# A change to a kernel

A Trainium2 kernel in Tile for eight cores. Each change is traced through the code before it is run; then its result is given, and at the end why.

## The inputs

From the reference program:

~~~python
kernel_name = 'mk_prb_d1_jaxref_r4_7df91a'
_drawn_inputs = setup_float32
def setup_float32(seed: int=0):
    np.random.seed(seed)
    _w = jnp.asarray
    def _L0_attn_setup():
        import math
        import jax, jax.numpy as jnp
        import numpy as np
        IN_F, OUT_F, HID = (1024, 1024, 1024)
        WINDOW, STRIPES = (6, 3)
        def make_sparse_mask(n_in=IN_F, n_out=OUT_F, window=WINDOW, stripes=STRIPES):
            m = np.zeros((n_in, n_out), dtype=np.float32)
            stride = int(math.sqrt(n_in))
            for k in range(stripes):
                ps = stride * k
                for i in range(0, n_in, window):
                    m[ps + i:ps + i + window, i:i + window] = 1.0
            mb = m.astype(bool)
            return jnp.asarray((mb | mb.T).astype(np.float32))
        key = jax.random.key(0)
        k1, k2, k3, k4 = jax.random.split(key, 4)
        scale = 1.0 / math.sqrt(IN_F)
        x = jax.random.normal(k1, (8, 192, IN_F), dtype=jnp.float32)
        w1 = jax.random.normal(k2, (HID, IN_F), dtype=jnp.float32) * scale
        w2 = jax.random.normal(k3, (OUT_F, HID), dtype=jnp.float32) * scale
        b2 = jax.random.normal(k4, (OUT_F,), dtype=jnp.float32) * scale
        return {'x': x, 'w1': w1, 'w2': w2, 'b2': b2, 'sparse_mask': make_sparse_mask()}
    _L0_attn_in = _L0_attn_setup()
    def _L0_ffn_setup():
        import jax, jax.numpy as jnp
        import numpy as np
        E4M3_MAX = 448.0
        E5M2_MAX = 57344.0
        EPS = 1e-12
        IN_FEATURES = 1024
        OUT_FEATURES = 1024
        BATCH, SEQ = (1, 512)
        def _amax_to_scale(amax, fp8_max):
            return fp8_max / jnp.maximum(amax, EPS)
        def _to_fp8_saturated(t, fp8_max, fp8_dtype):
            return jnp.clip(t, -fp8_max, fp8_max).astype(fp8_dtype)
        key = jax.random.key(0)
        kx, kw, kb = jax.random.split(key, 3)
        x = jax.random.normal(kx, (BATCH, SEQ, IN_FEATURES), dtype=jnp.float32)
        weight = jax.random.normal(kw, (OUT_FEATURES, IN_FEATURES), dtype=jnp.float32) * 0.02
        bias = jax.random.normal(kb, (OUT_FEATURES,), dtype=jnp.float32) * 0.02
        return {'x': x, 'weight': weight, 'bias': bias}
    _L0_ffn_in = _L0_ffn_setup()
    _d = {'L0_attn_x': _L0_attn_in['x'], 'L0_attn_w1': _L0_attn_in['w1'], 'L0_attn_w2': _L0_attn_in['w2'], 'L0_attn_b2': _L0_attn_in['b2'], 'L0_attn_sparse_mask': _L0_attn_in['sparse_mask'], 'L0_ffn_weight': _L0_ffn_in['weight'], 'L0_ffn_bias': _L0_ffn_in['bias']}
    _x0 = _d['L0_attn_x']
    _d['L0_attn_x'] = jax.random.normal(jax.random.fold_in(jax.random.key(0), 1), (8, 512, 1024), dtype=_x0.dtype)
    del _x0
    return _d
def setup_float32(seed=0):
    import zlib
    import numpy as np
    out = dict(_drawn_inputs(seed))
    spreads = {}
    factors = {'L0_attn_b2': 4.58, 'L0_ffn_bias': 3.428}
    for name, (base, spread) in spreads.items():
        noise = np.random.default_rng([zlib.crc32(name.encode()), seed]).standard_normal(out[name].shape)
        drawn = base * np.exp(spread * noise) if base else spread * noise
        out[name] = jnp.asarray(drawn.astype(out[name].dtype))
    for name, factor in factors.items():
        out[name] = (out[name] * factor).astype(out[name].dtype)
    return out
def setup_inputs():
    return {k: jnp.asarray(v).astype(jnp.bfloat16) for k, v in setup_float32(0).items()}
~~~

## The kernel

This version passes the check below.

~~~python
from concourse import bass, mybir
from concourse.libnrt import PhysicalAddress, get_dma_mask_from_physical, logical_to_physical_core_id
from concourse.masks import make_identity
F32 = mybir.dt.float32
BF = mybir.dt.bfloat16
ALU = mybir.AluOpType
ACT = mybir.ActivationFunctionType
AX = mybir.AxisListType
CORES = ("core_a", "core_b", "hbm")
C_X = float(2**21 + 1)
C_W = float(2**20 + 1)
def input_shard_spec():
    return {
        "L0_attn_x": (CORES, None, None),
        "L0_attn_w1": (None, "core_a"),
        "L0_attn_sparse_mask": ("core_a", None),
    }
def kernel(tc, ins, outs):
    nc = tc.nc
    x_d, w1_d, w2_d = ins["L0_attn_x"], ins["L0_attn_w1"], ins["L0_attn_w2"]
    b2_d, mask_d = ins["L0_attn_b2"], ins["L0_attn_sparse_mask"]
    fw_d, fb_d = ins["L0_ffn_weight"], ins["L0_ffn_bias"]
    out_d = outs[0]
    groups = [[(i, n0 + h, 256) for h in (0, 256)]
              for i, n0 in ((0, 0), (1, 0), (2, 0), (0, 512), (3, 0), (1, 512), (2, 512))]
    groups += [[(3, 512, 256)], [(3, 768, 256)]]
    pieces = [piece for group in groups for piece in group]
    last = [(3, 768, 128), (3, 896, 128)]
    with (
        tc.sbuf_pool(name="const", bufs=1) as cp,
        tc.sbuf_pool(name="work", bufs=2) as wp,
        tc.psum_pool(name="ptp", bufs=2) as ptp,
        tc.psum_pool(name="pacc", bufs=1) as pacc,
        tc.manual_schedule(),
    ):
        fw = cp.tile([128, 1024], BF, name="fw")
        x = [cp.tile([128, 1024], BF, name=f"x{i}") for i in range(4)]
        w2 = cp.tile([128, 2, 1024], BF, name="w2")
        w1 = [cp.tile([128, 2, 512], BF, name=f"w1_{k}") for k in range(4)]
        mask = cp.tile([128, 4, 2, 128], BF, name="mask")
        fbB = cp.tile([128, 1024], BF, name="fbB")
        b2B = cp.tile([128, 1024], BF, name="b2B")
        attn_mine = {(0, m): cp.tile([128, 2, 128], BF, name=f"attn_mine0{m}") for m in range(2)}
        attn_all = {(0, m): cp.tile([128, 8, 2, 128], BF, name=f"attn_all0{m}") for m in range(2)}
        attn_mine1 = cp.tile([128, 4, 128], BF, name="attn_mine1")
        attn_all1 = cp.tile([128, 8, 4, 128], BF, name="attn_all1")
        fwT = cp.tile([128, 2, 8, 64], BF, name="fwT")
        fwT_abs = cp.tile([128, 2, 8, 64], BF, name="fwT_abs")
        wqT_mine = [cp.tile([128, 8, 64], BF, name=f"wqT_mine{c}") for c in range(2)]
        wqT_all = {(0, m): cp.tile([128, 8, 4, 64], BF, name=f"wqT_all0{m}") for m in range(2)}
        wqT_all1 = cp.tile([128, 8, 8, 64], BF, name="wqT_all1")
        wm_mine = cp.tile([128, 1], F32, name="wm_mine")
        wm_all = cp.tile([128, 8, 1], F32, name="wm_all")
        xm_mine = cp.tile([128, 1], F32, name="xm_mine")
        xm_all = cp.tile([128, 8, 1], F32, name="xm_all")
        o = [cp.tile([128, n], BF, name=f"o{j}") for j, (_, _, n) in enumerate(pieces)]
        o_all = [cp.tile([128, 7, n], BF, name=f"o_all{j}") for j, (_, _, n) in enumerate(pieces)]
        bank = [pacc.tile([128, 512], F32, name=f"bank{n}") for n in range(6)]
        b2row = cp.tile([1, 1024], BF, name="b2row")
        w1v = w1_d[:, :].rearrange("(k p) s -> p k s", p=128)
        maskv = mask_d[:, :].rearrange("(i p) t -> p i t", p=128)
        def load_x(eng, i):
            eng.dma_start(out=x[i][:], in_=x_d[0, i * 128 : (i + 1) * 128, :])
        def load_w1(eng, k):
            eng.dma_start(out=w1[k][:], in_=w1v[:, 2 * k : 2 * k + 2, :])
        def load_w2(c):
            nc.sync.dma_start(out=w2[:, c, :], in_=w2_d[bass.ds(quarter * 128 + c * 512, 128), :])
        def load_mask(c):
            nc.sync.dma_start(out=mask[:, :, c, :], in_=maskv[:, :, bass.ds(quarter * 128 + c * 512, 128)])
        load_x(nc.sync, 0)
        load_x(nc.scalar, 1)
        load_w1(nc.scalar, 0)
        pid = nc.sync.partition_id()
        quarter = pid % 4
        load_w2(0)
        load_w1(nc.sync, 1)
        load_w1(nc.scalar, 2)
        nc.scalar.dma_start(out=b2row[:], in_=b2_d[:].rearrange("(o t) -> o t", o=1))
        load_w1(nc.sync, 3)
        load_mask(0)
        load_w2(1)
        for c in range(2):
            nc.sync.dma_start(out=fw[c * 64 : (c + 1) * 64, :], in_=fw_d[bass.ds(pid * 64 + c * 512, 64), :])
        load_x(nc.sync, 2)
        load_x(nc.sync, 3)
        warm = cp.tile([128, 512], BF, name="warm")
        nc.vector.memset(warm[:], 0.0)
        dummy = cp.tile([128, 8], BF, name="dummy")
        nc.scalar.activation(out=dummy[:], in_=warm[:, 0:8], func=ACT.Gelu)
        ident = cp.tile([128, 128], F32, name="ident")
        identb = cp.tile([128, 128], BF, name="identb")
        make_identity(nc, ident[:])
        nc.vector.tensor_copy(out=identb[:], in_=ident[:])
        ones = cp.tile([1, 128], F32, name="ones")
        nc.vector.memset(ones[:], 1.0)
        onesb = cp.tile([1, 128], BF, name="onesb")
        nc.vector.memset(onesb[:], 1.0)
        eps = cp.tile([128, 1], F32, name="eps")
        nc.vector.memset(eps[:], 1e-5)
        mhalf = cp.tile([128, 4], F32, name="mhalf")
        nc.vector.memset(mhalf[:], -0.5)
        def pe_warm(count):
            for n in range(count):
                nc.tensor.matmul(bank[(5, 1, 2)[n % 3]][:], warm[:, 0:128], warm[:], start=True, stop=True)
        stats = cp.tile([128, 4, 2, 6], F32, name="stats")
        mv = [cp.tile([128, 2], F32, name=f"mv{i}") for i in range(4)]
        rstd_t = cp.tile([128, 4], F32, name="rstd_t")
        nm_t = cp.tile([128, 4], F32, name="nm_t")
        rstd = [rstd_t[:, i : i + 1] for i in range(4)]
        nm = [nm_t[:, i : i + 1] for i in range(4)]
        nmr_t = cp.tile([128, 4], F32, name="nmr_t")
        nmr = [nmr_t[:, i : i + 1] for i in range(4)]
        ss_t = cp.tile([128, 4], F32, name="ss_t")
        xhi = cp.tile([128, 4], F32, name="xhi")
        xlo = cp.tile([128, 4], F32, name="xlo")
        g = [cp.tile([128, 2, 512], BF, name=f"g{i}") for i in range(4)]
        xnT = [cp.tile([128, 8, 128], BF, name=f"xnT{i}") for i in range(4)]
        xqT = [cp.tile([128, 8, 128], BF, name=f"xqT{i}") for i in range(4)]
        def partition_max(col, dst, n):
            p = bank[5][:, n * 128 : (n + 1) * 128]
            nc.tensor.matmul(p, col.to_broadcast([128, 128]), ident[:], start=False, stop=True, skip_group_check=True)
            nc.vector.tensor_reduce(out=dst, in_=p, axis=AX.X, op=ALU.max)
        def global_scale(all_, limit, name):
            m = cp.tile([128, 1], F32, name=name + "_m")
            nc.vector.tensor_reduce(out=m[:], in_=all_[:, :, 0], axis=AX.X, op=ALU.max)
            sc = cp.tile([128, 2], F32, name=name + "_s")
            nc.vector.tensor_scalar(out=sc[:, 1:2], in0=m[:], scalar1=1e-12, scalar2=1.0 / limit,
                                    op0=ALU.max, op1=ALU.mult)
            nc.vector.reciprocal(out=sc[:, 0:1], in_=sc[:, 1:2])
            return sc
        def rstd_ops(i):
            nc.gpsimd.tensor_tensor(out=rstd[i], in0=rstd[i], in1=mhalf[:, 0:1], op=ALU.pow)
            nc.gpsimd.tensor_tensor(out=nmr[i], in0=nm[i], in1=rstd[i], op=ALU.mult)
        def bn_half(i, h):
            nc.vector.bn_stats(out=stats[:, i, h, :], in_=x[i][:, h * 512 : (h + 1) * 512])
        def bn(i):
            bn_half(i, 0)
            bn_half(i, 1)
            bn_end(i)
        def bn_end(i):
            nc.vector.bn_aggr(out=mv[i][:], in_=stats[:, i, :, :])
            nc.vector.tensor_scalar(out=rstd[i], in0=mv[i][:, 1:2], scalar1=eps[:], scalar2=None, op0=ALU.add)
            nc.vector.tensor_scalar(out=nm[i], in0=mv[i][:, 0:1], scalar1=-1.0, scalar2=None, op0=ALU.mult)
            rstd_ops(i)
        def act_mean(i):
            nc.scalar.activation(out=fbB[:], in_=x[i][:], func=ACT.Identity, scale=-1.0 / 1024.0, accum_out=nm[i])
        def dve_mean(i):
            nc.vector.tensor_scalar(out=junk[0], in0=x[i][:], scalar1=-1.0 / 1024.0, scalar2=None, op0=ALU.mult, op1=ALU.add,
                                    accum_out=nm[i])
        def act_square(i):
            nc.scalar.activation(out=fbB[:], in_=x[i][:], func=ACT.Square, bias=nm[i], accum_out=ss_t[:, i : i + 1])
        def act_stats_end(lo, hi):
            nc.gpsimd.tensor_scalar(out=rstd_t[:, lo:hi], in0=ss_t[:, lo:hi], scalar1=1.0 / 1024.0, scalar2=eps[:],
                                    op0=ALU.mult, op1=ALU.add)
            nc.gpsimd.tensor_tensor(out=rstd_t[:, lo:hi], in0=rstd_t[:, lo:hi], in1=mhalf[:, lo:hi], op=ALU.pow)
            nc.gpsimd.tensor_tensor(out=nmr_t[:, lo:hi], in0=nm_t[:, lo:hi], in1=rstd_t[:, lo:hi], op=ALU.mult)
        junk = [xqT[i][:].rearrange("p k n -> p (k n)") for i in (1, 2, 3)]
        junk = [xqT[i][:].rearrange("p k n -> p (k n)") for i in (1, 2, 3)]
        def extreme(i, op, out):
            nc.vector.tensor_scalar(out=out, in0=x[i][:], scalar1=1.0, scalar2=None, op0=ALU.mult, op1=op,
                                    accum_out=(xhi if op == ALU.max else xlo)[:, i : i + 1])
        def centered_amax():
            nc.vector.tensor_tensor(out=xhi[:], in0=xhi[:], in1=nm_t[:], op=ALU.add)
            nc.vector.scalar_tensor_tensor(out=xlo[:], in0=xlo[:], scalar=-1.0, in1=nm_t[:], op0=ALU.mult, op1=ALU.subtract)
            nc.vector.tensor_tensor(out=xhi[:], in0=xhi[:], in1=xlo[:], op=ALU.max)
        def row_amax():
            xcol = cp.tile([128, 1], F32, name="xcol")
            nc.vector.tensor_tensor_reduce(out=xlo[:], in0=xhi[:], in1=rstd_t[:], scale=1.0, scalar=0.0, op0=ALU.mult,
                                           op1=ALU.max, accum_out=xcol[:])
            return xcol
        xn = {}
        def normalize(i):
            xn[i] = wp.tile([128, 1024], BF, name="xn", bufs=2)
            nc.gpsimd.tensor_scalar(out=xn[i][:], in0=x[i][:], scalar1=rstd[i], scalar2=nmr[i],
                                    op0=ALU.mult, op1=ALU.add)
        def normalize_act(i):
            xn[i] = wp.tile([128, 1024], BF, name="xn", bufs=2)
            nc.scalar.activation(out=xn[i][:], in_=x[i][:], func=ACT.Identity, scale=rstd[i], bias=nmr[i])
        def transposes(src):
            p = ptp.tile([128, 8, 128], BF, name="tp")
            for k in range(8):
                nc.tensor.transpose(p[:, k, :], src[:, k * 128 : (k + 1) * 128], identb[:])
            return p
        def transpose8(src, dst):
            p = transposes(src)
            nc.scalar.copy(out=dst, in_=p[:])
        with tc.collective(
            replica_groups=[list(range(8))],
            shared_outs=[t[:] for t in [*attn_all.values(), *wqT_all.values(), attn_all1, wqT_all1, wm_all, xm_all, *o_all]],
            sems=8 + len(pieces),
        ) as cc:
            s_wm, s_xm = cc.sems[:2]
            s_attn, s_wq = cc.sems[2:5], cc.sems[5:8]
            s_o = cc.sems[8:]
            def bcast(dst, src, sem):
                inc = cc.remote_dma_broadcast_einops(dst, src, remote_sem=sem, repeat="R p f -> S p R f")
                cc.wait_inc(sem, inc, acquire=[dst])
            pe_warm(12)
            bn(0)
            normalize(0)
            extreme(0, ALU.max, junk[0])
            extreme(0, ALU.min, junk[1])
            w2T = cp.tile([128, 2, 8, 128], BF, name="w2T")
            p = transposes(w2[:, 0, :])
            for h in range(2):
                nc.scalar.copy(out=w2T[:, 0, 4 * h : 4 * h + 4, :], in_=p[:, 4 * h : 4 * h + 4, :])
            nc.tensor.matmul(bank[0][:], onesb[:], b2row[:, 0:512], start=True, stop=True)
            transpose8(xn[0], xnT[0][:])
            for i in (1, 2):
                nc.scalar.copy(out=bank[i][:], in_=bank[0][:])
            bn(1)
            normalize(1)
            extreme(1, ALU.max, junk[2])
            extreme(1, ALU.min, junk[0])
            KS = [0, 1, 4, 5, 2, 3, 6, 7]
            def attn_mm(c, ks):
                def mm(i, k):
                    nc.tensor.matmul(bank[3 + c][:, i * 128 : i * 128 + 128],
                                     w1[k // 2][:, k % 2, i * 128 : (i + 1) * 128],
                                     w2T[:, c, k, :], start=(k == KS[0] and i == 0), stop=(k == KS[-1] and i == 3))
                for k in ks:
                    for i in range(4):
                        mm(i, k)
            def attn_mask(m):
                nc.vector.tensor_tensor(out=attn_mine[0, m][:], op=ALU.mult, in1=mask[:, 2 * m : 2 * m + 2, 0, :],
                                        in0=bank[3][:, m * 256 : m * 256 + 256].rearrange("p (h t) -> p h t", h=2))
            def attn_send(m):
                bcast(attn_all[0, m][:].rearrange("p r h t -> p r (h t)"),
                      attn_mine[0, m][:].rearrange("p h t -> p (h t)"), s_attn[m])
            def attn_rows(c, m, h, a, lo, hi):
                r = slice(a * 4 + lo // 128, a * 4 + hi // 128)
                return attn_all[0, m][:, r, h, :] if c == 0 else attn_all1[:, r, 2 * m + h, :]
            def wq_cols(c, m, r0, rn, k):
                return wqT_all[0, m][:, r0 : r0 + rn, k, :] if c == 0 else wqT_all1[:, r0 : r0 + rn, 4 * m + k, :]
            xb = [cp.tile([128, 2, 512], F32, name=f"xb{i}") for i in range(4)]
            def bias(i, c):
                cs = slice(c * 512, (c + 1) * 512)
                nc.gpsimd.tensor_tensor(out=xb[i][:, c, :], in0=x[i][:, cs], in1=fbB[:, cs], op=ALU.add)
            def y_pre(p, c, t0=0, t1=512):
                nc.scalar.copy(out=p[:, t0:t1], in_=b2B[:, c * 512 + t0 : c * 512 + t1])
            def y_part(p, i, c, lo, hi, t0=0, t1=512):
                for e in range(lo, hi):
                    m, a, h = e // 4, e // 2 % 2, e % 2
                    nc.tensor.matmul(p[:, t0:t1], xnT[i][:, 4 * a + 2 * m + h, :], attn_rows(c, m, h, a, t0, t1),
                                     start=False, stop=(e == 7), skip_group_check=True)
            def gelu(p, i, c, t0=0, t1=512):
                nc.scalar.activation(out=g[i][:, c, t0:t1], in_=p[:, t0:t1], func=ACT.Gelu)
            attn_mm(0, KS)
            for m in range(2):
                attn_mask(m)
                attn_send(m)
            nc.vector.memset(mask[:, 0, 1, 0:1], 0.0)
            load_mask(1)
            fw_abs = fwT_abs[:].rearrange("p c k n -> p (c k n)")
            nc.scalar.activation(out=fw_abs, in_=fw[:], func=ACT.Abs)
            p = transposes(w2[:, 1, :])
            nc.vector.tensor_copy(out=w2T[:, 1, :, :], in_=p[:])
            extreme(2, ALU.max, junk[1])
            wcol = cp.tile([128, 1], F32, name="wcol")
            nc.vector.tensor_scalar(out=junk[2], in0=fw_abs, scalar1=1.0, scalar2=None, op0=ALU.mult, op1=ALU.max,
                                    accum_out=wcol[:])
            act_mean(2)
            act_square(2)
            p = transposes(xn[1])
            attn_mm(1, KS[:5])
            dve_mean(3)
            act_square(3)
            nc.vector.tensor_copy(out=xnT[1][:], in_=p[:])
            partition_max(wcol[:], wm_mine[:], 0)
            bcast(wm_all[:], wm_mine[:], s_wm)
            attn_mm(1, KS[5:])
            extreme(2, ALU.min, junk[1])
            p = transposes(fw)
            extreme(3, ALU.max, junk[0])
            extreme(3, ALU.min, b2B[:])
            centered_amax()
            for dst, func in ((fwT, ACT.Copy), (fwT_abs, ACT.Abs)):
                nc.scalar.activation(out=dst[:].rearrange("p c k n -> p k c n"),
                                     in_=p[:].rearrange("p k (c n) -> p k c n", c=2), func=func)
            for row, dst in ((fb_d, fbB), (b2_d, b2B)):
                nc.sync.dma_start(out=dst[:], in_=row[:].rearrange("(o t) -> o t", o=1).to_broadcast([128, 1024]))
            act_stats_end(2, 4)
            y_part(bank[0], 0, 0, 0, 4)
            y_part(bank[1], 1, 0, 0, 4)
            xcol = row_amax()
            nc.vector.tensor_tensor(out=attn_mine1[:], in0=bank[4][:].rearrange("p (i t) -> p i t", i=4),
                                    in1=mask[:, :, 1, :], op=ALU.mult)
            y_part(bank[0], 0, 0, 4, 5)
            partition_max(xcol[:], xm_mine[:], 1)
            bcast(xm_all[:], xm_mine[:], s_xm)
            ws = global_scale(wm_all, 448.0, "ws")
            wsc = cp.tile([128, 1], F32, name="wsc")
            nc.vector.tensor_scalar(out=wsc[:], in0=ws[:, 0:1], scalar1=C_W, scalar2=None, op0=ALU.mult)
            bcast(attn_all1[:].rearrange("p r i t -> p r (i t)"), attn_mine1[:].rearrange("p i t -> p (i t)"), s_attn[2])
            normalize(3)
            normalize_act(2)
            big_w = [wp.tile([128, 512], F32, name=f"wbig{c}", bufs=1) for c in range(2)]
            low_w = [wp.tile([128, 512], F32, name=f"wlow{c}", bufs=1) for c in range(2)]
            def cols(t):
                return t.rearrange("p k n -> p (k n)")
            def quant_w_big(c):
                nc.vector.tensor_scalar(out=big_w[c][:], in0=cols(fwT_abs[:, c, :, :]), scalar1=wsc[:],
                                        scalar2=C_W * 2.0**-6, op0=ALU.mult, op1=ALU.max)
            def send_w0(m):
                bcast(wqT_all[0, m][:].rearrange("p r k n -> p r (k n)"),
                      wqT_mine[0][:, 4 * m : 4 * m + 4, :].rearrange("p k n -> p (k n)"), s_wq[m])
            y_part(bank[0], 0, 0, 5, 8)
            y_part(bank[1], 1, 0, 4, 5)
            val = wp.tile([128, 512], F32, name="wval", bufs=1)
            nc.scalar.activation(out=val[:], in_=cols(fwT[:, 1, :, :]), func=ACT.Copy, scale=ws[:, 0:1])
            quant_w_big(0)
            quant_w_big(1)
            nc.vector.scalar_tensor_tensor(out=low_w[0][:], in0=cols(fwT[:, 0, :, :]), scalar=ws[:, 0:1], in1=big_w[0][:],
                                           op0=ALU.mult, op1=ALU.subtract)
            nc.vector.tensor_tensor(out=cols(wqT_mine[0][:]), in0=big_w[0][:], in1=low_w[0][:], op=ALU.add)
            bias(0, 0)
            for m in range(2):
                send_w0(m)
            nc.gpsimd.tensor_tensor(out=low_w[1][:], in0=val[:], in1=big_w[1][:], op=ALU.subtract)
            nc.gpsimd.tensor_tensor(out=cols(wqT_mine[1][:]), in0=big_w[1][:], in1=low_w[1][:], op=ALU.add)
            bcast(wqT_all1[:].rearrange("p r k n -> p r (k n)"), wqT_mine[1][:].rearrange("p k n -> p (k n)"), s_wq[2])
            transpose8(xn[2], xnT[2][:])
            y_pre(bank[3], 0)
            y_part(bank[1], 1, 0, 5, 8)
            for i, c in ((1, 0), (2, 0), (0, 1), (3, 0), (1, 1), (2, 1), (3, 1)):
                bias(i, c)
            xs = global_scale(xm_all, 57344.0, "xs")
            xsc = cp.tile([128, 1], F32, name="xsc")
            nc.vector.tensor_scalar(out=xsc[:], in0=xs[:, 0:1], scalar1=C_X, scalar2=None, op0=ALU.mult)
            inv = cp.tile([128, 2], F32, name="inv")
            nc.vector.tensor_tensor(out=inv[:], in0=xs[:], in1=ws[:], op=ALU.mult)
            big_ = {}
            def quant_big(i):
                big_[i] = wp.tile([128, 1024], F32, name="big", bufs=2)
                nc.scalar.activation(out=big_[i][:], in_=xnT[i][:].rearrange("p k n -> p (k n)"), func=ACT.Copy,
                                     scale=xsc[:])
            low_ = {}
            def quant_low(i, lo=0, hi=1024):
                if lo == 0:
                    low_[i] = wp.tile([128, 1024], F32, name="low", bufs=1)
                nc.vector.scalar_tensor_tensor(out=low_[i][:, lo:hi], in0=xnT[i][:].rearrange("p k n -> p (k n)")[:, lo:hi],
                                               scalar=xs[:, 0:1], in1=big_[i][:, lo:hi], op0=ALU.mult, op1=ALU.subtract)
            def quant_add(i, lo=0, hi=1024):
                nc.vector.tensor_tensor(out=xqT[i][:].rearrange("p k n -> p (k n)")[:, lo:hi], in0=big_[i][:, lo:hi],
                                        in1=low_[i][:, lo:hi], op=ALU.add)
            big_[0] = wp.tile([128, 1024], F32, name="big", bufs=2)
            xnT0 = xnT[0][:].rearrange("p k n -> p (k n)")
            nc.vector.tensor_scalar(out=big_[0][:, 0:512], in0=xnT0[:, 0:512], scalar1=xsc[:], scalar2=None, op0=ALU.mult)
            transpose8(xn[3], xnT[3][:])
            nc.scalar.activation(out=big_[0][:, 512:1024], in_=xnT0[:, 512:1024], func=ACT.Copy, scale=xsc[:])
            quant_low(0, 0, 512)
            quant_add(0, 0, 512)
            quant_low(0, 512, 1024)
            quant_add(0, 512, 1024)
            y_part(bank[2], 2, 0, 0, 8)
            def f_pre(j, *banks):
                spans = groups[j] if j < 8 else last
                if len(banks) == 1:
                    spans = [(spans[0][0], spans[0][1], sum(piece[2] for piece in spans))]
                for p, (i, n0, n) in zip(banks, spans):
                    nc.scalar.activation(out=p[:, n0 % 512 : n0 % 512 + n],
                                         in_=xb[i][:].rearrange("p c n -> p (c n)")[:, n0 : n0 + n],
                                         func=ACT.Copy, scale=inv[:, 0:1])
            def ffn_mm(p, piece, m):
                i, n0, n = piece
                c, r0, rn = n0 // 512, n0 % 512 // 64, n // 64
                for k in range(4):
                    nc.tensor.matmul(p[:, n0 % 512 : n0 % 512 + n], xqT[i][:, 4 * m + k, :], wq_cols(c, m, r0, rn, k),
                                     start=False, stop=(m == 1 and k == 3), skip_group_check=True)
            def ffn_end(p, piece):
                i, n0, n = piece
                dst = o[pieces.index(piece)][:] if piece in pieces else o[-1][:, n0 - 768 : n0 - 768 + n]
                nc.vector.scalar_tensor_tensor(out=dst, in0=p[:, n0 % 512 : n0 % 512 + n],
                                               scalar=inv[:, 1:2],
                                               in1=g[i][:].rearrange("p c n -> p (c n)")[:, n0 : n0 + n],
                                               op0=ALU.mult, op1=ALU.add)
            def ffn(j, *banks):
                group = groups[j] if j < 8 else last
                order = [(n, m) for n in range(len(group)) for m in range(2)]
                if j == 0:
                    order.sort(key=lambda step: step[1])
                for n, m in order:
                    ffn_mm(banks[n % len(banks)], group[n], m)
                for n, piece in enumerate(group):
                    ffn_end(banks[n % len(banks)], piece)
            quant_big(1)
            f_pre(0, bank[4])
            gelu(bank[0], 0, 0)
            y_part(bank[3], 3, 0, 0, 8)
            quant_low(1)
            quant_add(1)
            quant_big(2)
            y_pre(bank[0], 1)
            f_pre(1, bank[5])
            gelu(bank[1], 1, 0)
            gelu(bank[2], 2, 0)
            ffn(0, bank[4])
            f_pre(2, bank[1])
            quant_low(2)
            quant_add(2)
            y_part(bank[0], 0, 1, 0, 4)
            ffn(1, bank[5])
            gelu(bank[3], 3, 0)
            quant_big(3)
            y_part(bank[0], 0, 1, 4, 8)
            f_pre(3, bank[2])
            quant_low(3)
            quant_add(3, 0, 512)
            gelu(bank[0], 0, 1)
            ffn(2, bank[1])
            quant_add(3, 512, 1024)
            f_pre(4, bank[3])
            ffn(3, bank[2])
            y_pre(bank[4], 1)
            f_pre(5, bank[0], bank[1])
            ffn(4, bank[3])
            y_part(bank[4], 1, 1, 0, 8)
            y_pre(bank[5], 1)
            gelu(bank[4], 1, 1)
            ffn(5, bank[0], bank[1])
            f_pre(6, bank[3], bank[4])
            y_pre(bank[2], 1, 0, 256)
            y_part(bank[5], 2, 1, 0, 8)
            y_pre(bank[0], 1, 256, 512)
            gelu(bank[5], 2, 1)
            ffn(6, bank[3], bank[4])
            f_pre(7, bank[1])
            y_part(bank[2], 3, 1, 0, 8, 0, 256)
            gelu(bank[2], 3, 1, 0, 256)
            f_pre(8, bank[5], bank[3])
            ffn(7, bank[1])
            y_part(bank[0], 3, 1, 0, 8, 256, 512)
            gelu(bank[0], 3, 1, 256, 512)
            ffn(8, bank[5], bank[3])
            def store(j, lo, hi, src):
                i, n0, n = pieces[j]
                nc.sync.dma_start(
                    out=out_d[lo:hi, i * 128 : (i + 1) * 128, n0 : n0 + n].rearrange("r p n -> p r n"), in_=src)
            for arm in tc.SwitchCoreId([mybir.EngineType.Pool, mybir.EngineType.SP], n=512):
                rank = arm.logical % 8
                node = arm.node_id_4
                phys = [logical_to_physical_core_id(arm.logical - rank + d, node, trn_type="TRN2") for d in range(8)]
                masks = [get_dma_mask_from_physical(phys[d], phys[0]) for d in range(8)]
                root = PhysicalAddress.from_phys(phys[0])
                for j in range(len(pieces)):
                    if rank:
                        cc.remote_dma(o_all[j][:, rank - 1, :], o[j][:], remote_sem=s_o[j], pid=root.pnc,
                                      routing_id=root.rid, dma_engine_mask=masks[rank])
                    else:
                        for group in groups:
                            for piece in group if pieces[j] == group[0] else []:
                                own = pieces.index(piece)
                                store(own, 0, 1, o[own][:].rearrange("p (r n) -> p r n", r=1))
                        cc.wait_inc(s_o[j], sum(m.bit_count() for m in masks[1:]), acquire=[o_all[j][:]])
                        store(j, 1, 8, o_all[j][:])
~~~

## The check

Each version is built for the chip and then run in the instruction-level simulator with its race detector on. The run must end, and the outputs must be finite and agree with the reference within bounds. A version can fail by a data race, a semaphore race, a deadlock, NaN or inf, wrong values, a read of memory that it has not written, or a refusal by the build. The simulator fills memory that was never written with NaN and refuses most reads of bytes that still belong to an earlier tile. Tile gives a tile its slot at its first write; tiles of one tag take their slots in the order in which the code first writes them, while other ready work may be reordered; a deadlock over slots is found when the kernel is built. The race detector takes semaphore waits and drains, with what follows from them, as order. Queue order serves between TensorE's matmuls and transposes, except in the row-tile case below; on another engine it does not order a compute instruction's write after an earlier compute instruction's read, whatever the distance. It also counts as data races, when nothing orders them, two engines on one PSUM bank and 32-partition quadrant, reads included; two matmuls from different row tiles of one tiling mode into one bank and quadrant; and two Pool instructions in which different Q7 cores both read or both write the same 16 partitions, the cores being counted from each operand's start partition. A wait on an engine's compute instruction covers its earlier compute instructions. Most reads of SBUF or PSUM bytes last written under another tensor's name are refused, padding included.

## Change 1, to the kernel above

~~~diff
--- before.py
+++ after.py
@@ -67,10 +67,10 @@
             nc.sync.dma_start(out=w2[:, c, :], in_=w2_d[bass.ds(quarter * 128 + c * 512, 128), :])
         def load_mask(c):
             nc.sync.dma_start(out=mask[:, :, c, :], in_=maskv[:, :, bass.ds(quarter * 128 + c * 512, 128)])
-        load_x(nc.sync, 0)
+        pid = nc.sync.partition_id()
+        load_x(nc.scalar, 0)
         load_x(nc.scalar, 1)
         load_w1(nc.scalar, 0)
-        pid = nc.sync.partition_id()
         quarter = pid % 4
         load_w2(0)
         load_w1(nc.sync, 1)
@@ -82,7 +82,6 @@
         for c in range(2):
             nc.sync.dma_start(out=fw[c * 64 : (c + 1) * 64, :], in_=fw_d[bass.ds(pid * 64 + c * 512, 64), :])
         load_x(nc.sync, 2)
-        load_x(nc.sync, 3)
         warm = cp.tile([128, 512], BF, name="warm")
         nc.vector.memset(warm[:], 0.0)
         dummy = cp.tile([128, 8], BF, name="dummy")
@@ -155,7 +154,6 @@
             nc.gpsimd.tensor_tensor(out=rstd_t[:, lo:hi], in0=rstd_t[:, lo:hi], in1=mhalf[:, lo:hi], op=ALU.pow)
             nc.gpsimd.tensor_tensor(out=nmr_t[:, lo:hi], in0=nm_t[:, lo:hi], in1=rstd_t[:, lo:hi], op=ALU.mult)
         junk = [xqT[i][:].rearrange("p k n -> p (k n)") for i in (1, 2, 3)]
-        junk = [xqT[i][:].rearrange("p k n -> p (k n)") for i in (1, 2, 3)]
         def extreme(i, op, out):
             nc.vector.tensor_scalar(out=out, in0=x[i][:], scalar1=1.0, scalar2=None, op0=ALU.mult, op1=op,
                                     accum_out=(xhi if op == ALU.max else xlo)[:, i : i + 1])
@@ -201,8 +199,10 @@
             extreme(0, ALU.max, junk[0])
             extreme(0, ALU.min, junk[1])
             w2T = cp.tile([128, 2, 8, 128], BF, name="w2T")
-            p = transposes(w2[:, 0, :])
             for h in range(2):
+                p = ptp.tile([128, 8, 128], BF, name="tp")
+                for k in range(4 * h, 4 * h + 4):
+                    nc.tensor.transpose(p[:, k, :], w2[:, 0, k * 128 : (k + 1) * 128], identb[:])
                 nc.scalar.copy(out=w2T[:, 0, 4 * h : 4 * h + 4, :], in_=p[:, 4 * h : 4 * h + 4, :])
             nc.tensor.matmul(bank[0][:], onesb[:], b2row[:, 0:512], start=True, stop=True)
             transpose8(xn[0], xnT[0][:])
@@ -249,29 +249,33 @@
             for m in range(2):
                 attn_mask(m)
                 attn_send(m)
+                if m == 0:
+                    nc.vector.memset(x[3][:, 0:1], 0.0)
+                    load_x(nc.sync, 3)
             nc.vector.memset(mask[:, 0, 1, 0:1], 0.0)
             load_mask(1)
+            p = transposes(w2[:, 1, :])
+            nc.scalar.copy(out=w2T[:, 1, 0:4, :], in_=p[:, 0:4, :])
+            nc.vector.tensor_copy(out=w2T[:, 1, 4:8, :], in_=p[:, 4:8, :])
             fw_abs = fwT_abs[:].rearrange("p c k n -> p (c k n)")
-            nc.scalar.activation(out=fw_abs, in_=fw[:], func=ACT.Abs)
-            p = transposes(w2[:, 1, :])
-            nc.vector.tensor_copy(out=w2T[:, 1, :, :], in_=p[:])
+            nc.gpsimd.tensor_scalar(out=fw_abs, in0=fw[:], scalar1=0.0, scalar2=None, op0=ALU.abs_max)
             extreme(2, ALU.max, junk[1])
             wcol = cp.tile([128, 1], F32, name="wcol")
             nc.vector.tensor_scalar(out=junk[2], in0=fw_abs, scalar1=1.0, scalar2=None, op0=ALU.mult, op1=ALU.max,
                                     accum_out=wcol[:])
+            extreme(2, ALU.min, junk[0])
             act_mean(2)
             act_square(2)
             p = transposes(xn[1])
             attn_mm(1, KS[:5])
             dve_mean(3)
             act_square(3)
-            nc.vector.tensor_copy(out=xnT[1][:], in_=p[:])
+            nc.scalar.copy(out=xnT[1][:], in_=p[:])
             partition_max(wcol[:], wm_mine[:], 0)
             bcast(wm_all[:], wm_mine[:], s_wm)
             attn_mm(1, KS[5:])
-            extreme(2, ALU.min, junk[1])
             p = transposes(fw)
-            extreme(3, ALU.max, junk[0])
+            extreme(3, ALU.max, junk[1])
             extreme(3, ALU.min, b2B[:])
             centered_amax()
             for dst, func in ((fwT, ACT.Copy), (fwT_abs, ACT.Abs)):
~~~

### Trace

1. The hunks, in order.
 - `pid = nc.sync.partition_id()` moves ahead of the loads; `load_x(0)` goes from the sync queue to the scalar queue.
 - The early `load_x(nc.sync, 3)` is removed.
 - One of two identical `junk = [...]` lines is removed.
 - The first w2 transposes are split over two "tp" tiles, four blocks each.
 - After `attn_send(0)`: a VectorE memset of `x[3][:, 0:1]`, then `load_x(nc.sync, 3)`.
 - The second w2 transposes move ahead of the Abs; their evacuation is split between ScalarE (`w2T[:,1,0:4]`) and VectorE (`w2T[:,1,4:8]`). The Abs of `fw` moves to Pool as `abs_max` with 0.0.
 - `extreme(2, ALU.min)` moves earlier and writes `junk[0]`; `xnT[1]` is evacuated by ScalarE; `extreme(3, ALU.max)` writes `junk[1]`.

2. The queue moves. `quarter = pid % 4` still follows `pid`, and `load_w2(0)`, the first user of `quarter`, follows both. `x[0]` is written by one DMA on the scalar queue; `bn(0)` reads it under the same name. Tile generates the semaphore wait from the tile's access history. This closes with the DMA's full completion count, which the Trainium skill's DMA page gives as the sign that the data landed.

3. The duplicate `junk`. Both lines build the same three views over `xqT[1..3]`, so one remains with the same value.

4. The split "tp" tiles. `ptp` has bufs=2; each tile is 8*128*2 = 2048 bytes, one bank. Two slots plus six `bank` tiles make 8 banks, unchanged. For h=0, p#1 gets k=0..3 and the copy reads `p[:, 0:4]`; for h=1, p#2 gets k=4..7 and the copy reads `p[:, 4:8]`. Is an unwritten half read? The reads equal the written blocks exactly, so no. `w2T[:, 0]` is fully covered by the two copies. Next, `transpose8(xn[0])` takes a third "tp" tile, slot 0, after p#1's copy; the copies precede it on ScalarE and need nothing later. No cycle forms. Each transpose writes 128 bf16 in unit step, an even run starting on a 4-byte boundary, the form the PSUM page of the Trainium skill describes as landing in place. The transposes clear bank bits, but these banks hold no accumulation.

5. Tags afterwards. Previously: w2c0, xn0, w2c1, xn1, fw, xn2, xn3. Now w2c0a, w2c0b, xn0, w2c1, xn1, fw, xn2, xn3. w2c1 takes the slot of w2c0b, xn1 that of xn0, fw that of w2c1, xn2 that of xn1. In program order each release's reader is written before the next tile's first write: w2c1's copies come before `transposes(fw)`; xn1's scalar copy comes before `transposes(fw)` as well. xn2's transpose needs xn1 released, which happened. The schedule is manual, so engine order is code order.

6. Engine cycles. ScalarE now runs: copy w2T c1, act_mean(2), act_square(2), act_square(3), copy xnT[1]. `act_square(3)` needs `nm[3]` from `dve_mean(3)` on VectorE. VectorE runs: attn_mask(0), memset x3, attn_mask(1), memset mask, copy w2T c1 half, extreme(2,max), wcol, extreme(2,min), dve_mean(3). `dve_mean(3)` waits for the x[3] DMA, which waits for the memset, done earlier. wcol waits for Pool's Abs; Pool's earlier work includes normalize(0), normalize(1) and their rstd_ops, which are fed by earlier VectorE work. PE's `attn_mm(1, KS[:5])` waits for both w2T halves. Then PE's `partition_max(wcol)` waits for wcol. No loop.

7. x[3]. Is a writer unordered? The memset writes column 0 only, then the DMA writes all of `x[3]` on sync: WAW on the same tile, tracked, so the DMA waits for the VectorE instruction. The other 1023 columns have no earlier access. First readers are `dve_mean(3)`, `act_square(3)`, later `extreme(3)`, `normalize(3)`, `bias(3)`, all after the DMA in code. sync also carries `load_mask(1)` next, which waits for the mask memset on VectorE, later than the x3 memset; no inversion. This closes with the completion wait.

8. The mask memset and load. `attn_mask` reads `mask[:, :, 0, :]`; the memset touches `[:,0,1,0:1]`; `load_mask(1)` writes `[:, :, 1, :]`. Unchanged.

9. The Pool Abs. `fw` is SBUF BF, `fw_abs` is SBUF BF, 128 partitions by 1024; no PSUM operand, so GpSimd's restriction does not apply. Is `abs_max` with scalar2=None legal on Pool, and does it equal |x|? abs_max(x, 0) = max(|x|, |0|) = |x|, exact in bf16. `ALU.abs_max` is a name the old kernel did not use; no printed line shows the op set of Pool, and the Trainium skill does not say. Pool already runs tensor_scalar with mult/add and tensor_tensor with pow. For the race rule on Q7 cores, operands start at partition 0 on both sides, so core k meets only its own partitions. `fw` comes from two DMAs on 64 partitions each, both waited for. The later overwrite of `fwT_abs` by ScalarE's `ACT.Abs` follows wcol's read on VectorE: a WAR across engines, waited for; the Pool write is also ordered through wcol.

10. The junk moves. Writes of `junk[0]` (xqT[1]): extreme(0,max), extreme(1,min), extreme(2,min), dve_mean(3), all VectorE. `junk[1]` (xqT[2]): extreme(0,min), extreme(2,max), extreme(3,max). `junk[2]` (xqT[3]): extreme(1,max), wcol. Are write-after-write pairs on one engine a race? Nothing reads them before the `quant_add` writes, and Tile tracks WAW on the tile, emitting waits. Real writes of `xqT[1]`, `[2]`, `[3]` in `quant_add` come on VectorE much later.

11. xhi and xlo. `extreme(2, min)` fills `xlo[:,2]` before `centered_amax`; `extreme(3)` fills column 3. All four columns of each are written. `nm[2]` comes from act_mean(2) and `nm[3]` from dve_mean(3), both before `centered_amax`. `fbB` scratch from the ACT statistics is unchanged, and its bias load comes later in code.

12. PSUM collisions. The two w2c1 copies run on ScalarE and VectorE from one "tp" tile, hence one bank and all four quadrants, at different columns. Could they overlap? The PSUM page of the Trainium skill says such ACT and DVE reads collide. The language's bank tracker serializes any same-bank pair of two engines within a tensor, reads included, so the VectorE copy waits for the ScalarE copy. The same tracker covered `attn_mask` against PE.

13. Weighing. No unwritten read, slot cycle or unordered pair was found. The riskiest new access is the pair of reads of `p` by two engines, closed by the same-bank serialization between `nc.scalar.copy(... p[:, 0:4, :])` and `nc.vector.tensor_copy(... p[:, 4:8, :])`. The remaining doubt is the Pool `abs_max` being refused, on which no printed line bears. A pass is forecast.

Verdict before the run: it passes the check (chance of passing: 80 in 100).

### Result

The version was refused by the build.

~~~text
AssertionError: tensor_scalar on nc.gpsimd: op0=abs_max and op1=bypass must each be one of bypass, add, subtract, mult, max, min, is_equal, is_gt, is_ge, is_le, is_lt, the Pool engine's TENSOR_SCALAR op set (neuron-cc: NCC_IXCG966 "Instruction engine check failed (Pool)"; a bit-vector op pair is a Vector-engine-only form there, NCC_IBIR766). not_equal and the bit-vector ops run on nc.vector.tensor_scalar; divide, pow, mod and abs_max on neither engine's tensor_scalar
~~~

## Why change 1 failed

Another version passed the same check. Against the failing version:

~~~diff
--- before.py
+++ after.py
@@ -258,7 +258,7 @@
             nc.scalar.copy(out=w2T[:, 1, 0:4, :], in_=p[:, 0:4, :])
             nc.vector.tensor_copy(out=w2T[:, 1, 4:8, :], in_=p[:, 4:8, :])
             fw_abs = fwT_abs[:].rearrange("p c k n -> p (c k n)")
-            nc.gpsimd.tensor_scalar(out=fw_abs, in0=fw[:], scalar1=0.0, scalar2=None, op0=ALU.abs_max)
+            nc.scalar.activation(out=fw_abs, in_=fw[:], func=ACT.Abs)
             extreme(2, ALU.max, junk[1])
             wcol = cp.tile([128, 1], F32, name="wcol")
             nc.vector.tensor_scalar(out=junk[2], in0=fw_abs, scalar1=1.0, scalar2=None, op0=ALU.mult, op1=ALU.max,
~~~

The build stopped on the line that change 1 put in place of the ScalarE Abs: `nc.gpsimd.tensor_scalar(out=fw_abs, in0=fw[:], scalar1=0.0, scalar2=None, op0=ALU.abs_max)`. With `scalar2=None` the instruction carries op0=abs_max and op1=bypass, which is the pair the assertion prints.

The rule that decides the case comes from the message: op0 and op1 of a Pool `tensor_scalar` must each be one of bypass, add, subtract, mult, max, min and the five listed comparisons. bypass is in that list and abs_max is not. The message adds that divide, pow, mod and abs_max run on neither engine's `tensor_scalar`, so moving the same form to VectorE would not make it legal.

Operand memory, shapes, ordering and values play no part in the refusal: the pair of ops alone fails the assertion.

The repair has one hunk. It restores `nc.scalar.activation(out=fw_abs, in_=fw[:], func=ACT.Abs)`, which writes the same absolute values under the same name with a ScalarE function. That cures the fault, because the illegal instruction is gone. The rest of change 1 stays in the version that passed.

On a chip. The build refuses this version, so no program exists and nothing reaches a chip.

The trace in hindsight. Step 9 went wrong. It reached the right line, asked "Is `abs_max` with scalar2=None legal on Pool", and settled only that the arithmetic is exact, noting that no printed line shows Pool's op set. It then leaned on "Pool already runs tensor_scalar with mult/add and tensor_tensor with pow" and left legality open. Step 13 named the possible refusal and still forecast a pass.

The printed code held a hint. Every Pool `tensor_scalar` in the passing kernel uses mult and add only, while pow is always issued as `nc.gpsimd.tensor_tensor(... op=ALU.pow)`, even directly after a `tensor_scalar` in `act_stats_end`. So pow on `tensor_tensor` was no evidence for `tensor_scalar`, and `ALU.abs_max` appeared nowhere before. The hint does not prove the rule; the exact list is in the message.

Step 5 says the transposes of `fw` take the slot of the second w2 tile. Counting alternate slots, w2c0a, xn0, xn1 and xn2 share one and w2c0b, w2c1, fw and xn3 the other, so that is correct. Step 12's serialization of the two "tp" reads is consistent with the repaired version passing with both copies kept.

To carry over. When a change moves an operation to Pool `tensor_scalar`, check each of op0 and op1 against that instruction's op set on that engine; an op accepted by Pool `tensor_tensor`, such as pow, shows nothing about `tensor_scalar`.
